# A change to a kernel

A Trainium2 kernel in raw Bass. Each change is traced through the code before it is run; then its result is given, and at the end why.

## The inputs

From the reference program:

~~~python
kernel_name = 'mk_hybrid_d2_jaxref_r8_68a1e7'
~~~

The reference program's inputs, by name, type and shape:

~~~text
L0_attn_a_x: float32 [2, 512, 256]
L0_attn_a_Wq: float32 [256, 2048]
L0_attn_a_Wk: float32 [256, 2048]
L0_attn_a_Wv: float32 [256, 2048]
L0_attn_a_Wo: float32 [2048, 256]
L0_attn_a_betas: float32 [1, 16, 1, 128]
L0_attn_b_Wq: float32 [256, 2048]
L0_attn_b_bq: float32 [2048]
L0_attn_b_Wk: float32 [256, 2048]
L0_attn_b_bk: float32 [2048]
L0_attn_b_Wv: float32 [256, 2048]
L0_attn_b_bv: float32 [2048]
L0_attn_b_Wo: float32 [2048, 256]
L0_attn_b_bo: float32 [256]
L0_ffn_gate_w: float32 [8, 256]
L0_ffn_shared_gate_w: float32 [1, 256]
L0_ffn_shared_gate_up_w: float32 [1408, 256]
L0_ffn_shared_down_w: float32 [256, 704]
L0_ffn_w13: float32 [8, 352, 256]
L0_ffn_w2: float32 [8, 256, 176]
L1_attn_a_Wq: float32 [256, 256]
L1_attn_a_bq: float32 [256]
L1_attn_a_Wk: float32 [64, 256]
L1_attn_a_bk: float32 [64]
L1_attn_a_Wv: float32 [64, 256]
L1_attn_a_bv: float32 [64]
L1_attn_a_Wo: float32 [256, 256]
L1_attn_a_bo: float32 [256]
L1_attn_b_Wq: float32 [256, 256]
L1_attn_b_Wk: float32 [256, 64]
L1_attn_b_Wv: float32 [256, 64]
L1_attn_b_Wout: float32 [256, 256]
L1_ffn_gate_w: float32 [8, 256]
L1_ffn_w1: float32 [8, 256, 352]
L1_ffn_w2: float32 [8, 176, 256]
L1_ffn_sw1: float32 [176, 256]
L1_ffn_sw2: float32 [176, 256]
L1_ffn_sw3: float32 [256, 176]
~~~

## The kernel

This version passes the check below. Parts that the changes do not touch are left out, as marked.

~~~python
from contextlib import ExitStack
import concourse.bass as bass
from concourse import mybir
ALU = mybir.AluOpType
ACT = mybir.ActivationFunctionType
AX = mybir.AxisListType
F32 = mybir.dt.float32
F32R = mybir.dt.float32r
BF16 = mybir.dt.bfloat16
U32 = mybir.dt.uint32
I32 = mybir.dt.int32
P = 128
B, S, D = 2, 512, 256
TOK = B * S
NT = TOK // P
TB = S // P
DC = D // P
HALF = 512
NHALF = TOK // HALF
LN_EPS = 1e-5
NEG = -1e30
N_EXP, TOP_K, INTER = 8, 2, 176
SHARED0, SHARED1 = 704, 176
GATES = 10
IHALF = INTER // 2
TILES = (TOK * TOP_K + N_EXP * (P - 1)) // P
SH_GATE, SH_UP, SH_DOWN = 0, DC * P, 2 * DC * P
SH_COLS = SH_DOWN + D
EXP_DOWN = 2 * DC * INTER
EXP_COLS = EXP_DOWN + 2 * D
ROWS = TOP_K * NT
XG_RING, Y_RING = 8, 4
AT_ORDER = P
AT_OWNER = AT_ORDER + 2 * N_EXP * N_EXP
AT_SLOT = AT_OWNER + TILES * N_EXP
AT_TILE = AT_SLOT + P
AT_BLOCK = AT_TILE + TILES
AT_PART = AT_BLOCK + ROWS
TABLE_COLS = AT_PART + 1 + TILES
def f32(ap):
    return ap.bitcast(F32)
def spread(ap, n):
    return ap.unsqueeze(len(ap.shape)).broadcast_to([*ap.shape, n])
def signals(n):
    return n + 1
class Chain:
    def __init__(self, engine, sem):
        self.engine, self.sem, self.n = engine, sem, 0
    def __call__(self, instruction):
        self.n += 1
        instruction.then_inc(self.sem, 1)
        self.engine.wait_ge(self.sem, self.n)
def product(pe, out, stationary, moving, first, last):
    (sh, sl), (mh, ml) = stationary, moving
    pe.matmul(out, sh, mh, start=first, stop=False, skip_group_check=True)
    pe.matmul(out, sh, ml, start=False, stop=False, skip_group_check=True)
    return pe.matmul(out, sl, mh, start=False, stop=last, skip_group_check=True)
class Semaphores:
    def __init__(self, nc, name):
        self.nc, self.name, self.all = nc, name, []
    def __call__(self, what):
        self.all.append(self.nc.alloc_semaphore(f"{self.name}_{what}"))
        return self.all[-1]
    def __enter__(self):
        return self
    def __exit__(self, *_):
        self.nc.clear_and_free_semaphores(self.all)
        self.nc.all_engine_barrier()
class Norm:
# ... lines 70 to 128 stand in the diff
            act.wait_ge(self.turned, k + 1)
            act.activation(self.res.xh[:, c, h * HALF:(h + 1) * HALF], self.banks[k],
                           ACT.Copy).then_inc(self.hi_done, 1)
def ffn_stage(nc, name, res, shared, experts, gate_w, routing, scratch, owner_is_gated, renormalise):
    n_shared = shared.shape[0]
    n_first = n_shared if n_shared < 4 else n_shared - 2
    x_rows, y_rows = scratch
    with ExitStack() as ctx:
        sem = ctx.enter_context(Semaphores(nc, name))
        sb = lambda what, shape, dt=F32: ctx.enter_context(nc.sbuf_tensor(f"{name}_{what}", shape, dt))
        banks = [ctx.enter_context(nc.psum_tensor(f"{name}_bank{i}", [P, HALF], F32)) for i in range(8)]
        acc, gate_bank, up_bank = banks[:4], (banks[4], banks[6]), (banks[5], banks[7])
        logit_bank, token_bank, rank_bank, list_bank = banks[0:2], banks[2], banks[3], banks[0]
        xt_bank, u_bank, ht_bank, y_bank = (banks[4], banks[7]), banks[5:7], banks[0:2], banks[2:4]
        norm = Norm(nc, ctx, sem, f"{name}_ln", res, [b[:] for b in banks[4:8]])
        raw = sb("raw", [P, 3, SH_COLS])
        w_hi, w_lo = sb("w_hi", [P, 3, SH_COLS], F32R), sb("w_lo", [P, 3, SH_COLS], F32R)
        e = sb("expert_w", [P, N_EXP, EXP_COLS])
        tables = sb("routing", [P, TABLE_COLS])
        order = tables[:, AT_ORDER:AT_OWNER].rearrange("p (a e f) -> p a e f", a=2, e=N_EXP)
        tile_of_expert = tables[:, AT_OWNER:AT_SLOT].rearrange("p (i e) -> p i e", e=N_EXP)
        slot_iota, tile_iota = tables[:, AT_SLOT:AT_TILE], tables[:, AT_TILE:AT_BLOCK]
        block_id, partition = tables[:, AT_BLOCK:AT_PART], tables[:, AT_PART:AT_PART + 1]
        spare_row = tables[:, AT_PART + 1:AT_PART + 1 + TILES]
        earlier, ones = sb("earlier", [P, P], BF16), sb("ones", [P, P], BF16)
        gate_raw = sb("gate_raw", [P, DC, P])
        gate_hi, gate_lo = sb("gate_hi", [P, DC, P], F32R), sb("gate_lo", [P, DC, P], F32R)
        logits_t = sb("logits_t", [P, TOK])
        logits, shifted = sb("logits", [P, NT, GATES]), sb("shifted", [P, NT, N_EXP])
        probs, row_max, row_sum = sb("probs", [P, NT, N_EXP]), sb("row_max", [P, NT]), sb("row_sum", [P, NT])
        gate_exp = sb("gate_exp", [P, NT])
        top8, at8 = sb("top8", [P, NT, 8]), sb("at8", [P, NT, 8], U32)
        at_f = sb("at_f", [P, NT, TOP_K])
        hit = sb("hit", [P, TOP_K, NT, N_EXP])
        hits = sb("hits", [P, NT, N_EXP], BF16)
        token_w = sb("token_w", [P, NT, TOP_K])
        full = sb("full", [P, N_EXP], I32)
        tiles = sb("tiles", [P, N_EXP])
        before = sb("before", [P, 2, N_EXP, N_EXP])
        base, upto = sb("base", [P, N_EXP]), sb("upto", [P, N_EXP])
        slot, mine = sb("slot", [P, NT, N_EXP]), sb("mine", [P, TOP_K, NT, N_EXP])
        position = sb("position", [P, ROWS])
        in_tile_int, in_tile, in_slot = sb("in_tile_int", [P, ROWS], I32), sb("in_tile", [P, ROWS]), sb("in_slot", [P, ROWS])
        slot_hit = sb("slot_hit", [P, ROWS, P], BF16)
        tile_hit = sb("tile_hit", [P, ROWS, 3, TILES], BF16)
        row, spare = sb("row", [P, TILES]), sb("spare", [P, TILES])
        to_row, from_row = sb("to_row", [P, TILES], I32), sb("from_row", [P, TILES], I32)
        passed, owner_f = sb("passed", [P, TILES, N_EXP]), sb("owner_f", [P, TILES])
        owner = sb("owner", [P, TILES], I32)
        silu, h_full = sb("silu", [P, NHALF, HALF]), sb("h_full", [P, NHALF, HALF])
        h_hi, h_lo = sb("h_hi", [P, 2, TOK], F32R), sb("h_lo", [P, 2, TOK], F32R)
        xg = sb("xg", [P, XG_RING, D])
        yg = sb("yg", [P, TOP_K, NT, D])
        xe = sb("xe", [P, 2, D])
        silu_e, h_e = sb("silu_e", [P, 2, INTER]), sb("h_e", [P, 2, INTER])
        he = sb("he", [P, 2, 2 * P])
        y = sb("y", [P, Y_RING, D])
        raw_loaded = [sem(f"raw_loaded{i}") for i in range(3)]
        raw_hi_done, raw_lo_done = sem("raw_hi_done"), sem("raw_lo_done")
        w_used = sem("w_used")
        tables_loaded, earlier_made = sem("tables_loaded"), sem("earlier_made")
        gate_loaded, gate_hi_done, gate_split = sem("gate_loaded"), sem("gate_hi_done"), sem("gate_split")
# ... lines 191 to 210 left out
        def _(sp):
            sp.dma_start(gate_raw[:], gate_w).then_inc(gate_loaded, 16)
# ... lines 213 to 228 left out
        def _(pool):
            norm.gpsimd(pool)
            for h in range(NHALF):
                pool.wait_ge(norm.normed, (h + 1) * TB)
                pool.dma_start(x_rows[h * HALF:(h + 1) * HALF, :].rearrange("(t p) d -> p t d", p=P),
                               norm.xn[:, h * TB:(h + 1) * TB, :]).then_inc(x_stored, 16)
# ... lines 235 to 246 left out
            pool.wait_ge(x_stored, 16 * NHALF)
# ... lines 248 to 255 left out
        def _(pe):
            def fill(bank, column, n, half):
                at = slice(half * HALF, (half + 1) * HALF)
                for c in range(DC):
                    w = slice(column + c * P, column + (c + 1) * P)
                    last = product(pe, bank[:], (w_hi[:, n % 3, w], w_lo[:, n % 3, w]),
                                   (res.xh[:, c, at], res.xl[:, c, at]), c == 0, c == DC - 1)
# ... lines 263 to 301 left out
            norm.tensor(pe)
            pe.wait_ge(gate_split, 1)
            for half in range(NHALF):
                pe.wait_ge(norm.lo_done, norm.ready(half))
                at = slice(half * HALF, (half + 1) * HALF)
                for c in range(DC):
                    last = product(pe, logit_bank[half][:], (gate_hi[:, c, :], gate_lo[:, c, :]),
                                   (res.xh[:, c, at], res.xl[:, c, at]), c == 0, c == DC - 1)
                last.then_inc(logits_ready, 1)
            pe.wait_ge(logits_copied, NHALF)
            for t in range(NT):
                last = pe.matmul(token_bank[:, t * 16:(t + 1) * 16], logits_t[:, t * P:(t + 1) * P], res.ident[:, 0:16],
# ... lines 314 to 330 left out
            def turn_x(i):
# ... lines 332 to 336 left out
                for c in range(DC):
                    last = pe.transpose(xt_bank[i % 2][:, c * P:(c + 1) * P],
                                        xg[:, i % XG_RING, c * P:(c + 1) * P], res.ident[:])
# ... lines 340 to 352 left out
            def turn_h(i):
# ... lines 354 to 358 left out
                for c in range(2):
                    last = pe.transpose(ht_bank[i % 2][0:IHALF, c * P:(c + 1) * P],
                                        h_e[:, i % 2, c * IHALF:(c + 1) * IHALF], res.ident[:])
# ... lines 362 to 412 left out
        def _(act):
# ... lines 414 to 419 left out
            act.activation(gate_hi[:], gate_raw[:], ACT.Copy).then_inc(gate_hi_done, 1)
            high(0)
            norm.scalar(act)
            for n in range(1, at_once):
                high(n)
            for half in range(NHALF):
                act.wait_ge(logits_ready, half + 1)
                act.activation(logits_t[:, half * HALF:(half + 1) * HALF], logit_bank[half][:],
# ... lines 428 to 432 left out
            def shared_run(some):
                for n in some:
                    for half in range(NHALF):
# ... lines 436 to 441 left out
                    for half in range(NHALF):
                        act.wait_ge(h_done, 2 * n + half + 1)
                        act.activation(h_hi[:, n % 2, half * HALF:(half + 1) * HALF], h_full[:, half, :],
                                       ACT.Copy).then_inc(h_hi_done, 1)
                    if 1 <= n and n + 2 < n_shared:
                        high(n + 2)
            shared_run(range(n_first))
            def x_out(i):
                act.wait_ge(xt_ready, i + 1)
                if i >= 2:
                    act.wait_ge(u_ready, i - 1)
                act.activation(xe[:, i % 2, :], xt_bank[i % 2][:, 0:D], ACT.Copy).then_inc(xe_done, 1)
            def silu_of(i):
                act.wait_ge(u_ready, i + 1)
                if i >= 2:
                    act.wait_ge(h_e_done, i - 1)
                act.activation(silu_e[:, i % 2, :], u_bank[i % 2][:, 0:INTER], ACT.Silu).then_inc(silu_e_done, 1)
            def h_out(i):
                act.wait_ge(ht_ready, i + 1)
                if i >= 2:
                    act.wait_ge(y_ready, i - 1)
                act.activation(he[0:IHALF, i % 2, :], ht_bank[i % 2][0:IHALF, 0:D], ACT.Copy).then_inc(he_done, 1)
            def y_out(i):
                act.wait_ge(y_ready, i + 1)
                if i >= Y_RING:
                    act.wait_ge(y_stored[i % Y_RING], 16 * (i // Y_RING))
                act.activation(y[:, i % Y_RING, :], y_bank[i % 2][:, 0:D], ACT.Copy).then_inc(y_done, 1)
            x_out(0)
            x_out(1)
            silu_of(0)
            x_out(2)
            silu_of(1)
            h_out(0)
            for i in range(TILES):
                if i + 3 < TILES:
                    x_out(i + 3)
                if i + 2 < TILES:
                    silu_of(i + 2)
                y_out(i)
                if i + 1 < TILES:
                    h_out(i + 1)
            shared_run(range(n_first, n_shared))
        @block.vector
        def _(dve):
            then = Chain(dve, step)
            def low(n):
                hi, lo = halves(n)
                dve.wait_ge(raw_hi_done, n + 1)
                dve.tensor_tensor(lo, raw[:, n % 3, :], f32(hi), ALU.subtract).then_inc(raw_lo_done, 1)
            def h_of(n, half):
                dve.wait_ge(silu_done, 2 * n + half + 1)
                dve.wait_ge(up_ready, 2 * n + half + 1)
                if n:
                    dve.wait_ge(h_hi_done, 2 * n + half - 1)
                    dve.wait_ge(h_lo_done, 2 * n + half - 1)
                dve.tensor_tensor(h_full[:, half, :], up_bank[half][:], silu[:, half, :], ALU.mult).then_inc(h_done, 1)
            def h_low(n, half):
                at = slice(half * HALF, (half + 1) * HALF)
                dve.wait_ge(h_hi_done, 2 * n + half + 1)
                dve.wait_ge(h_done, 2 * n + half + 1)
# ... lines 502 to 513 stand in the diff
            dve.tensor_copy(earlier[:], tables[:, 0:P]).then_inc(earlier_made, 1)
            dve.wait_ge(logits_back, 1)
            then(dve.tensor_copy(logits[:], token_bank[:, 0:NT * 16].rearrange("p (t g) -> p t g", g=16)[:, :, 0:GATES]))
            then(dve.tensor_reduce(row_max[:], logits[:, :, 0:N_EXP], AX.X, ALU.max))
            dve.tensor_tensor(shifted[:], logits[:, :, 0:N_EXP], spread(row_max[:], N_EXP),
                              ALU.subtract).then_inc(shifted_done, 1)
            dve.wait_ge(exp_done, 2 if owner_is_gated else 1)
            then(dve.tensor_reduce(row_sum[:], probs[:], AX.X, ALU.add))
            then(dve.reciprocal(row_sum[:], row_sum[:]))
            then(dve.tensor_tensor(probs[:], probs[:], spread(row_sum[:], N_EXP), ALU.mult))
            for t in range(NT):
                last = dve.max(top8[:, t, :], probs[:, t, :])
            then(last)
            for t in range(NT):
                last = dve.max_index(at8[:, t, :], top8[:, t, :], probs[:, t, :])
            then(last)
            then(dve.tensor_copy(at_f[:], at8[:, :, 0:TOP_K]))
            for k in range(TOP_K):
                last = dve.tensor_tensor(hit[:, k, :, :], res.iota[:], spread(at_f[:, :, k], N_EXP), ALU.is_equal)
            then(last)
            dve.tensor_tensor(hits[:], hit[:, 0, :, :], hit[:, 1, :, :], ALU.add).then_inc(hits_done, 1)
            h_of(0, 0)
            dve.wait_ge(ranked, 1)
            then(dve.tensor_scalar(full[:], rank_bank[:, NT * N_EXP:(NT + 1) * N_EXP], float(P - 1), None,
                                   ALU.add))
            then(dve.tensor_scalar(full[:], full[:], 7, None, ALU.logical_shift_right))
            then(dve.tensor_copy(tiles[:], full[:]))
            then(dve.tensor_tensor(before[:], order, tiles[:].unsqueeze(1).unsqueeze(1).broadcast_to([P, 2, N_EXP, N_EXP]),
                                   ALU.mult))
            then(dve.tensor_reduce(base[:], before[:, 0, :, :], AX.X, ALU.add))
            then(dve.tensor_tensor(slot[:], rank_bank[:, 0:NT * N_EXP].rearrange("p (t e) -> p t e", e=N_EXP),
                                   base[:].unsqueeze(1).broadcast_to([P, NT, N_EXP]), ALU.add))
            then(dve.tensor_tensor(mine[:], hit[:], slot[:].unsqueeze(1).broadcast_to([P, TOP_K, NT, N_EXP]), ALU.mult))
            then(dve.tensor_reduce(position[:].rearrange("p (k t) -> p k t", k=TOP_K), mine[:], AX.X, ALU.add))
            then(dve.tensor_copy(in_tile_int[:], position[:]))
            then(dve.tensor_scalar(in_tile_int[:], in_tile_int[:], 7, None, ALU.logical_shift_right))
            then(dve.tensor_copy(in_tile[:], in_tile_int[:]))
            dve.scalar_tensor_tensor(in_slot[:], in_tile[:], -float(P), position[:], ALU.mult, ALU.add)
            then(dve.tensor_tensor(tile_hit[:, :, 2, :], tile_iota.unsqueeze(1).broadcast_to([P, ROWS, TILES]),
                                   spread(in_tile[:], TILES), ALU.is_equal))
            dve.tensor_tensor(tile_hit[:, :, 0, :], tile_hit[:, :, 2, :], spread(block_id, TILES), ALU.mult)
            then(dve.tensor_scalar(tile_hit[:, :, 1, :], tile_hit[:, :, 2, :], partition, None, ALU.mult))
            for h in range(2):
                some = slice(h * ROWS // 2, (h + 1) * ROWS // 2)
                dve.tensor_tensor(slot_hit[:, some, :], slot_iota.unsqueeze(1).broadcast_to([P, ROWS // 2, P]),
                                  spread(in_slot[:, some], P), ALU.is_equal).then_inc(slot_hit_done, 1)
            h_of(0, 1)
            h_low(0, 0)
            dve.wait_ge(listed, 1)
            found = list_bank[:, 0:3 * TILES].rearrange("p (a i) -> p a i", a=3)
            then(dve.tensor_scalar(row[:], found[:, 0, :], float(P), None, ALU.mult))
            then(dve.tensor_tensor(row[:], row[:], found[:, 1, :], ALU.add))
            then(dve.tensor_tensor(spare[:], found[:, 2, :], spare_row, ALU.mult))
            then(dve.tensor_tensor(row[:], row[:], spare[:], ALU.subtract))
            then(dve.scalar_tensor_tensor(to_row[:], row[:], float(ROWS * P), spare_row, ALU.add, ALU.add))
            dve.tensor_scalar(from_row[:], to_row[:], TOK - 1, None, ALU.bitwise_and).then_inc(rows_known, 1)
            h_low(0, 1)
            then(dve.tensor_reduce(upto[:], before[:, 1, :, :], AX.X, ALU.add))
            then(dve.tensor_tensor(passed[:], tile_of_expert, upto[:].unsqueeze(1).broadcast_to([P, TILES, N_EXP]),
# ... lines 573 to 575 left out
            def shared_run(some):
                for n in some:
                    for half in range(NHALF):
                        h_of(n, half)
                    for half in range(NHALF):
# ... lines 581 to 583 left out
            def add_shared(b, run):
                dve.wait_ge(w_used, run)
                if owner_is_gated:
                    for t in (2 * b, 2 * b + 1):
                        last = dve.scalar_tensor_tensor(res.x[:, t, :], acc[b][:, t % 2 * D:(t % 2 + 1) * D], gate_exp[:, t:t + 1],
                                                        res.x[:, t, :], ALU.mult, ALU.add)
# ... lines 590 to 594 left out
            if renormalise:
# ... lines 596 to 598 left out
                then(dve.tensor_tensor(token_w[:], top8[:, :, 0:TOP_K], spread(row_sum[:], TOP_K), ALU.mult))
# ... lines 600 to 604 left out
            def h_of_tile(i):
# ... lines 606 to 608 left out
                dve.tensor_tensor(h_e[:, i % 2, :], u_bank[i % 2][:, INTER:2 * INTER], silu_e[:, i % 2, :],
                                  ALU.mult).then_inc(h_e_done, 1)
# ... lines 611 to 620 left out
            for t in range(NT):
                dve.wait_ge(y_back[t // 2], 16 * TOP_K)
                for k in range(TOP_K):
                    then(dve.scalar_tensor_tensor(res.x[:, t, :], yg[:, k, t, :], token_w[:, t, k:k + 1], res.x[:, t, :],
                                                  ALU.mult, ALU.add))
# ... lines 626 to 632 left out
def wide_stage(nc, name, res, t):
    scale = 1.0 / DH ** 0.5
    with ExitStack() as ctx:
        sem = ctx.enter_context(Semaphores(nc, name))
        sb = lambda what, shape, dt=F32: ctx.enter_context(nc.sbuf_tensor(f"{name}_{what}", shape, dt))
        banks = [ctx.enter_context(nc.psum_tensor(f"{name}_bank{i}", [P, HALF], F32)) for i in range(8)]
        acc, s_bank, t_bank, o_bank, fill_bank = banks[:2], banks[2:4], banks[4:6], banks[6], banks[7]
        ring = (*s_bank, *t_bank)
        norm = Norm(nc, ctx, sem, f"{name}_ln", res, [b[:] for b in ring])
        scratch = sb("scratch", [P, 2 * TB, HALF])
        wq_raw = scratch[:].rearrange("p (c a) n -> p c (a n)", c=DC)
        probs = scratch[:].rearrange("p (u r) n -> p u r n", u=2)
        probs_t = sb("probs_t", [P, TB, HALF])
# ... lines 646 to 663 left out
        turned, probs_t_done = sem("turned"), sem("probs_t_done")
# ... lines 665 to 711 left out
        def _(pool):
            norm.gpsimd(pool)
            def split(i, some):
                for p in some:
# ... lines 716 to 721 left out
                    pool.tensor_tensor(w_lo[:, p, :], w_raw[:, p, :], f32(w_hi[:, p, :]),
                                       ALU.subtract).then_inc(w_split[p], 1)
# ... lines 724 to 730 left out
            pool.wait_ge(norm.normed, NT)
# ... lines 732 to 737 left out
        def _(pe):
            norm.tensor(pe)
            pe.wait_ge(norm.lo_done, norm.ready(0))
# ... lines 741 to 743 left out
            def fill(i, b, kind, f, bank):
                both = lambda c, at: (res.xh[:, c, at], res.xl[:, c, at])
# ... lines 746 to 752 left out
                if kind == "q":
                    for j in range(2):
                        sub = slice((2 * f + j) * DH, (2 * f + j + 1) * DH)
                        for c in range(DC):
                            both_batches = tuple(x[:, c, :].rearrange("p (b n) -> p b n", b=B)[:, :, bass.ds(i * P, P)]
                                                 for x in (res.xh, res.xl))
# ... lines 759 to 791 left out
            def turn(h, n, u):
                if u == 2:
                    pe.wait_ge(probs_t_done, 3 * n + 1)
                for r in UNIT_ROWS[u]:
                    pe.wait_ge(probs_done, 4 * n + r + 1)
                    for j in range(r + 1):
                        at = ROW_AT[r] + j * P
                        last = pe.transpose(turned_bank(h, u)[:, at:at + P], probs[:, h % 2, r, j * P:(j + 1) * P], res.ident[:])
                last.then_inc(turned, 1)
# ... lines 801 to 846 left out
            for g, (kind, f) in enumerate(FIRST_FILLS):
                if g == 2:
                    pe.wait_ge(norm.lo_done, norm.ready(1))
# ... lines 850 to 859 left out
        def _(act):
            norm.scalar(act)
# ... lines 862 to 874 left out
            def turned_back(h, n, u):
                act.wait_ge(turned, 3 * n + u + 1)
# ... lines 877 to 914 left out
        def _(dve):
            for one in (acc_read,):
                dve.sem_inc(one, 1)
            norm.vector(dve)
            dve.wait_ge(k_hi_done, 1)
            dve.tensor_tensor(w_lo[:, 0, :], w_raw[:, 0, :], f32(w_hi[:, 0, :]), ALU.subtract).then_inc(w_split[0], 1)
            dve.wait_ge(wq_hi_done, 1)
            dve.tensor_tensor(wq_lo[:], wq_raw, f32(wq_hi[:]), ALU.subtract).then_inc(wq_split, 1)
            dve.wait_ge(bias_loaded, 32)
            dve.tensor_scalar(bq[:], bq[:], scale, None, ALU.mult).then_inc(bq_scaled, 1)
            dve.wait_ge(bq_scaled, 1)
            def evacuated(i, b, kind, f, bank):
                if kind == "q":
                    dve.wait_ge(q_ready, Q_FILLS * i + f + 1)
                    subs = slice(2 * f, 2 * f + 2)
                    for b1, to in ((0, q[:, 0, :]), (1, q_next[:])):
                        last = dve.scalar_tensor_tensor(
                            to.rearrange("p (t s) -> p s t", s=HEADS)[:, subs, :],
                            bank[:].rearrange("p (s b t) -> p s b t", s=2, b=B)[:, :, b1, :], scale,
                            spread(bq[:, subs], P), ALU.mult, ALU.add)
# ... lines 935 to 945 left out
            def normalise(h, n, u):
                for r in UNIT_ROWS[u]:
                    one = row_sum[:, 4 * h + r:4 * h + r + 1]
                    dve.wait_ge(exp_done, 4 * n + r + 1)
                    dve.reciprocal(one, one).then_inc(inverse_done, 1)
                    dve.wait_ge(inverse_done, 4 * n + r + 1)
                    mine = probs[:, h % 2, r, 0:(r + 1) * P]
                    dve.tensor_scalar(mine, mine, one, None, ALU.mult).then_inc(probs_done, 1)
# ... lines 954 to 958 left out
            def unit(i, b, more):
                U = B * i + b
                for h in range(GROUP):
# ... lines 962 to 967 left out
                    if follows:
                        row_max(*after, 0)
                        row_max(*after, 1)
                        normalise(*after, 0)
                        normalise(*after, 1)
                    next_fills(fills[0])
                    dve.wait_ge(o_hi_done, n + 1)
                    dve.tensor_tensor(o_lo[:], o_bank[:], f32(o_hi[:]), ALU.subtract).then_inc(o_lo_done, 1)
                    next_fills(fills[1])
                    if follows:
                        row_max(*after, 2)
                        normalise(*after, 2)
# ... lines 980 to 985 left out
            for u in range(3):
                normalise(0, 0, u)
# ... lines 988 to 995 left out
def causal_gqa_stage(nc, name, res, t):
    with ExitStack() as ctx:
        sem = ctx.enter_context(Semaphores(nc, name))
        sb = lambda what, shape, dt=F32: ctx.enter_context(nc.sbuf_tensor(f"{name}_{what}", shape, dt))
        banks = [ctx.enter_context(nc.psum_tensor(f"{name}_bank{i}", [P, HALF], F32)) for i in range(8)]
        acc, s_bank, t_bank, o_bank = banks[:2], banks[2:5], banks[5:7], banks[7]
        norm = Norm(nc, ctx, sem, f"{name}_ln", res, [b[:] for b in banks[2:6]])
# ... lines 1003 to 1024 left out
        turned, probs_t_done = sem("turned"), sem("probs_t_done")
# ... lines 1026 to 1048 left out
        def _(pool):
            for one in (wo_split,):
                pool.sem_inc(one, 1)
            norm.gpsimd(pool)
            def split(raw, hi, lo, hi_done, value, done):
                pool.tensor_tensor(hi, raw, res.zero[:].broadcast_to(raw.shape), ALU.add).then_inc(hi_done, 1)
                pool.wait_ge(hi_done, value)
                pool.tensor_tensor(lo, raw, f32(hi), ALU.subtract).then_inc(done, 1)
# ... lines 1057 to 1070 left out
            pool.wait_ge(norm.normed, NT)
# ... lines 1072 to 1076 left out
        def _(pe):
            for one in (o_ready, out_done,):
                pe.sem_inc(one, 1)
            norm.tensor(pe)
            pe.wait_ge(norm.lo_done, NHALF * DC)
            pe.wait_ge(kv_split, 1)
            pair = lambda hi, lo, *at: (hi[(slice(None), *at)], lo[(slice(None), *at)])
            for b in range(B):
                for c in range(DC):
                    last = product(pe, banks[2 + b][:], pair(kv_hi, kv_lo, slice((2 * c + 1) * P, (2 * c + 2) * P)),
                                   pair(res.xh, res.xl, c, slice(b * S, (b + 1) * S)), c == 0, c == DC - 1)
                last.then_inc(k_ready, 1)
            for h in range(NT // 2):
                for j in range(2):
                    for c in range(DC):
                        at = slice((2 * h + j) * P, (2 * h + j + 1) * P)
                        last = product(pe, banks[4 + h][:, j * WHOLE:(j + 1) * WHOLE], pair(res.xh, res.xl, c, at),
# ... lines 1094 to 1096 left out
            def project_q(c, b):
                U = B * c + b
                pe.wait_ge(wq_split, c + 1)
                for k in range(DC):
                    last = product(pe, o_bank[:], pair(w_hi, w_lo, slice(k * P, (k + 1) * P)),
                                   pair(res.xh, res.xl, k, slice(b * S, (b + 1) * S)), k == 0, k == DC - 1)
# ... lines 1103 to 1111 left out
            def turn(g, n, u):
                if g or u == 2:
                    pe.wait_ge(probs_t_done, 3 * n + u - 1)
                for r in UNIT_ROWS[u]:
                    pe.wait_ge(probs_done, 4 * n + r + 1)
                    for j in range(r + 1):
                        at = ROW_AT[r] + j * P
                        last = pe.transpose(t_bank[(3 * g + u) % 2][:, at:at + P], probs[:, g % 2, r, j * P:(j + 1) * P],
                                            res.ident[:])
                last.then_inc(turned, 1)
# ... lines 1122 to 1167 left out
        def _(act):
            norm.scalar(act)
# ... lines 1170 to 1184 left out
            def turned_back(g, n, u):
                act.wait_ge(turned, 3 * n + u + 1)
# ... lines 1187 to 1210 left out
        def _(dve):
            for one in (acc_read, o_lo_done,):
                dve.sem_inc(one, 1)
            norm.vector(dve)
            dve.wait_ge(loaded, 16 * 7)
            for b in range(B):
                dve.wait_ge(k_ready, b + 1)
                dve.scalar_tensor_tensor(k[:, b * S:(b + 1) * S], banks[2 + b][:], bk[:, 0:1], turn_k[:],
                                         ALU.add, ALU.mult).then_inc(k_done, 1)
            for h in range(NT // 2):
                dve.wait_ge(v_ready, h + 1)
                dve.tensor_tensor(v[:, 2 * h:2 * h + 2, :], banks[4 + h][:].rearrange("p (j n) -> p j n", n=WHOLE)[:, :, 0:P],
                                  bv[:].unsqueeze(1).broadcast_to([P, 2, P]), ALU.add).then_inc(v_done, 1)
            dve.wait_ge(k_cleared, 2)
            def rotate_q(c, b):
# ... lines 1226 to 1228 left out
                dve.scalar_tensor_tensor(q[:], o_bank[:], bq[:, bass.ds(c, 1)], turn_q[:],
                                         ALU.add, ALU.mult).then_inc(q_done, 1)
            def low_q(b, U):
                dve.wait_ge(q_hi_done, U + 1)
                dve.tensor_tensor(q_lo[:, b, :], q[:], f32(q_hi[:, b, :]), ALU.subtract).then_inc(q_lo_done, 1)
            rotate_q(0, 0)
            low_q(0, 0)
            for b in range(B):
                for g in range(KV_HEADS):
                    slot, at = slice(g * SLOT, (g + 1) * SLOT), slice(b * S, (b + 1) * S)
                    dve.wait_ge(k_hi_done, b * KV_HEADS + g + 1)
                    dve.tensor_tensor(k_lo[slot, g, at], k[slot, at], f32(k_hi[slot, g, at]),
                                      ALU.subtract).then_inc(k_lo_done, 1)
# ... lines 1242 to 1246 left out
            def normalise(g, n, u):
                for r in UNIT_ROWS[u]:
                    one = row_sum[:, 4 * g + r:4 * g + r + 1]
                    dve.wait_ge(exp_done, 4 * n + r + 1)
                    dve.reciprocal(one, one).then_inc(inverse_done, 1)
                    dve.wait_ge(inverse_done, 4 * n + r + 1)
                    mine = probs[:, g % 2, r, 0:(r + 1) * P]
                    dve.tensor_scalar(mine, mine, one, None, ALU.mult).then_inc(probs_done, 1)
# ... lines 1255 to 1259 left out
            def unit(c, b, more):
                U = B * c + b
                for g in range(KV_HEADS):
# ... lines 1263 to 1266 left out
                    normalise(g, n, 2)
                    for b1, g1 in following:
                        row_max(g1, n + 1, 1)
                        normalise(g1, n + 1, 0)
                        row_max(g1, n + 1, 2)
                        normalise(g1, n + 1, 1)
# ... lines 1273 to 1280 left out
                dve.tensor_tensor(o_lo[:], o_bank[:], f32(o_hi[:]), ALU.subtract).then_inc(o_lo_done, 1)
# ... lines 1282 to 1285 left out
            for u in range(2):
                normalise(0, 0, u)
# ... lines 1288 to 1291 left out
def rms_gqa_stage(nc, name, res, t):
    with ExitStack() as ctx:
        sem = ctx.enter_context(Semaphores(nc, name))
        sb = lambda what, shape, dt=F32: ctx.enter_context(nc.sbuf_tensor(f"{name}_{what}", shape, dt))
        banks = [ctx.enter_context(nc.psum_tensor(f"{name}_bank{i}", [P, HALF], F32)) for i in range(8)]
        acc, s_bank, o_bank, sum_bank = banks[:2], banks[2:6], banks[6], banks[7]
        v_bank = (*acc, o_bank, s_bank[2])
        norm = Norm(nc, ctx, sem, f"{name}_ln", res, [b[:] for b in s_bank])
# ... lines 1300 to 1309 left out
        power, rms = sb("power", [P, 2 * NT]), sb("rms", [P, 2, NT])
# ... lines 1311 to 1334 left out
        pair = lambda hi, lo, *at: (hi[(slice(None), *at)], lo[(slice(None), *at)])
# ... lines 1336 to 1356 left out
        def _(pool):
            norm.gpsimd(pool)
            pool.memset(power[:], -0.5).then_inc(rms_step, 1)
# ... lines 1360 to 1363 left out
            for n, f in enumerate((2, 3)):
# ... lines 1365 to 1367 left out
                pool.tensor_tensor(w_lo[:, f, :], w_raw[:, f, :], f32(w_hi[:, f, :]), ALU.subtract).then_inc(pool_split, 1)
            pool.wait_ge(sums_read, 2)
            pool.tensor_scalar(rms[:, 0, :], square_sums[:, :, 0], 1.0 / (Q_HEADS * HD), RMS_EPS, ALU.mult, ALU.add).then_inc(rms_step, 1)
            pool.tensor_scalar(rms[:, 1, :], square_sums[:, :, 1], 1.0 / (KV_HEADS * HD), RMS_EPS, ALU.mult, ALU.add).then_inc(rms_step, 1)
            pool.wait_ge(rms_step, 3)
            flat = rms[:].rearrange("p a t -> p (a t)")
            pool.tensor_tensor(flat, flat, power[:], ALU.pow).then_inc(rms_step, 1)
            pool.wait_ge(rms_step, 4)
            pool.tensor_scalar(rms[:, 0, :], rms[:, 0, :], HD ** -0.5, None, ALU.mult).then_inc(rms_done, 1)
        @block.tensor
        def _(pe):
            for one in (scores_ready, o_ready, sum_spread, out_done,):
                pe.sem_inc(one, 1)
            norm.tensor(pe)
            pe.wait_ge(norm.lo_done, NHALF * DC)
# ... lines 1383 to 1392 left out
            for m, (b, f) in enumerate(fills):
# ... lines 1394 to 1399 left out
                for c in range(DC):
                    at = slice(c * P, (c + 1) * P)
                    w = pair(w_hi, w_lo, f, at) if f < PER_KV else pair(kv_hi, kv_lo, slice((2 * c + 1) * P, (2 * c + 2) * P))
                    last = product(pe, s_bank[m % 4][:], w, pair(res.xh, res.xl, c, batch(b)), c == 0, c == DC - 1)
# ... lines 1404 to 1407 left out
            for h in range(NT // 2):
                if h == 3:
                    pe.wait_ge(fill_squared, 7)
                for j in range(2):
                    for c in range(DC):
                        at = slice((2 * h + j) * P, (2 * h + j + 1) * P)
                        last = product(pe, v_bank[h][:, j * WHOLE:(j + 1) * WHOLE], pair(res.xh, res.xl, c, at),
# ... lines 1415 to 1418 left out
            def spread(b, a, bank):
                if 2 * b + a:
                    pe.wait_ge(rms_applied, 2 * b + a)
                for j in range(TB):
                    last = pe.matmul(bank[:, j * P:(j + 1) * P], rms[:, a, b * TB + j:b * TB + j + 1].broadcast_to([P, P]),
                                     res.ident[:], start=j == 0, stop=True, skip_group_check=True)
# ... lines 1425 to 1502 left out
        def _(act):
            norm.scalar(act)
# ... lines 1505 to 1540 left out
        def _(dve):
            for one in (o_done,):
                dve.sem_inc(one, 1)
            norm.vector(dve)
            dve.wait_ge(kv_hi_done, 1)
            dve.tensor_tensor(kv_lo[:], kv_raw[:], f32(kv_hi[:]), ALU.subtract).then_inc(kv_split, 1)
            for f in range(2):
                dve.wait_ge(w_hi_done, f + 1)
                dve.tensor_tensor(w_lo[:, f, :], w_raw[:, f, :], f32(w_hi[:, f, :]), ALU.subtract).then_inc(w_split, 1)
# ... lines 1550 to 1557 left out
            def apply_rms(b, a, bank):
# ... lines 1559 to 1561 left out
                dve.tensor_tensor(scaled[:, 2 * a, :], bank[:], cos[:], ALU.mult)
                dve.tensor_tensor(scaled[:, 2 * a + 1, :], bank[:], sin[:], ALU.mult).then_inc(rms_applied, 1)
            def rotate(b, f, bank):
# ... lines 1565 to 1570 left out
                dve.tensor_tensor(turned_part[:], bank[:], scaled[:, a + 1, :], ALU.mult).then_inc(half_read, 1)
                dve.tensor_tensor(now, now, scaled[:, a, :], ALU.mult).then_inc(cos_part, 1)
# ... lines 1573 to 1575 left out
            def low_k(b):
                for g in range(KV_HEADS):
                    slot = slice(g * SLOT, (g + 1) * SLOT)
                    dve.wait_ge(k_hi_done, b * KV_HEADS + g + 1)
                    dve.tensor_tensor(k_lo[slot, g, batch(b)], qk[slot, PER_KV, batch(b)], f32(k_hi[slot, g, batch(b)]),
                                      ALU.subtract).then_inc(k_lo_done, 1)
            def split_q(b, c, G):
                dve.wait_ge(q_hi_done, G + 1)
                dve.tensor_tensor(q_lo[:], qk[:, bass.ds(c, 1), batch(b)].rearrange("p a n -> p (a n)"), f32(q_hi[:]),
                                  ALU.subtract).then_inc(q_lo_done, 1)
            def divide(G):
# ... lines 1587 to 1589 left out
                dve.tensor_tensor(o[:], o[:], o_raw[:], ALU.mult).then_inc(o_done, 1)
# ... lines 1591 to 1594 left out
                dve.tensor_tensor(o_lo[:], o[:], f32(o_hi[:]), ALU.subtract).then_inc(o_lo_done, 1)
# ... lines 1596 to 1627 left out
def recurrent_stage(nc, name, res, t):
    scale = 1.0 / DH ** 0.5
    with ExitStack() as ctx:
        sem = ctx.enter_context(Semaphores(nc, name))
        sb = lambda what, shape, dt=F32: ctx.enter_context(nc.sbuf_tensor(f"{name}_{what}", shape, dt))
        memory_bank = [ctx.enter_context(nc.psum_tensor(f"{name}_memory{b}", [P, 2, HALF], F32)) for b in range(B)]
        work = [ctx.enter_context(nc.psum_tensor(f"{name}_work{i}", [P, HALF], F32)) for i in range(4)]
# ... lines 1635 to 1637 left out
        norm = Norm(nc, ctx, sem, f"{name}_ln", res, [w[:] for w in work],
# ... lines 1639 to 1668 left out
        turned, probs_t_done, dot_ready, dot_done = sem("turned"), sem("probs_t_done"), sem("dot_ready"), sem("dot_done")
# ... lines 1670 to 1706 left out
        def _(sp):
# ... lines 1708 to 1713 left out
            def group(G, more, between):
# ... lines 1715 to 1717 left out
                between()
# ... lines 1719 to 1731 left out
            def reload():
                sp.wait_ge(norm.normed, NT)
# ... lines 1734 to 1749 left out
        def _(pool):
# ... lines 1751 to 1754 left out
            norm.gpsimd(pool)
            def split(G, part, n):
# ... lines 1757 to 1761 left out
                pool.tensor_tensor(w_lo[:, slot, :], w_raw[:, RAW[slot], :], f32(w_hi[:, slot, :]),
                                   ALU.subtract).then_inc(w_split[slot], 1)
# ... lines 1764 to 1780 left out
        def _(pe):
            for one in (turned, dot_ready, out_done,):
                pe.sem_inc(one, 1)
            norm.tensor(pe)
            pe.wait_ge(norm.lo_done, norm.ready(0))
            pe.wait_ge(mask_step, 2)
            def fill(G, m, slot, bank, ready):
                b, h = divmod(m, GROUP)
                for c in range(DC):
                    w = slice(c * WIDE + h * DH, c * WIDE + (h + 1) * DH)
                    last = product(pe, bank[:], (w_hi[:, slot, w], w_lo[:, slot, w]),
                                   (res.xh[:, c, batch(b)], res.xl[:, c, batch(b)]), c == 0, c == DC - 1)
# ... lines 1793 to 1799 left out
            def v_fill(G, j, bank):
                for c in range(DC):
                    w, at = slice(c * WIDE, (c + 1) * WIDE), slice(j * P, (j + 1) * P)
                    last = product(pe, bank[:], (res.xh[:, c, at], res.xl[:, c, at]),
                                   (w_hi[:, 1, w], w_lo[:, 1, w]), c == 0, c == DC - 1)
                last.then_inc(v_ready, 1)
            def turn_sigma_k(G, m, bank):
                pe.wait_ge(sigma_done, 2 * CHAINS * G + m + 1)
                for j in range(PAIRS):
                    at = slice(j * P, (j + 1) * P)
                    last = pe.transpose(bank[:, at], in_order[:, m, at], res.ident[:])
# ... lines 1811 to 1852 left out
            def attend(G, m):
                pe.wait_ge(probs_done, CHAINS * G + m + 1)
                pe.wait_ge(probs_t_done, signals(CHAINS * G + m))
                for j in range(TB):
                    last = pe.transpose(work[2][:, j * P:(j + 1) * P], probs[:, m % 2, j, :], res.ident[:])
                last.then_inc(turned, 1)
                b, h = divmod(m, GROUP)
# ... lines 1860 to 1865 left out
            def turn_read(G, m):
                if m >= 2:
                    pe.wait_ge(att_done, signals(2 * CHAINS * G + 2 * (m - 1)))
                for j in range(PAIRS):
                    last = pe.transpose(work[2 + m % 2][:, j * P:(j + 1) * P], read_nat[:, m, j, :], res.ident[:])
# ... lines 1871 to 1911 left out
            for m in range(CHAINS):
                if m == GROUP:
                    pe.wait_ge(norm.lo_done, norm.ready(1))
# ... lines 1915 to 1917 left out
        def _(act):
# ... lines 1919 to 1922 left out
            norm.scalar(act)
# ... lines 1924 to 1931 left out
            def exponentials(G, m):
                act.wait_ge(max_done, CHAINS * G + m + 1)
                act.wait_ge(turned, signals(CHAINS * G + max(m - 1, 0)))
# ... lines 1935 to 1938 left out
            def softmax_part(G, m):
                act.wait_ge(turned, signals(CHAINS * G + m + 1))
# ... lines 1941 to 1992 left out
        def _(dve):
# ... lines 1994 to 2002 left out
            norm.vector(dve)
# ... lines 2004 to 2011 left out
            def low_parts(G):
                for n, slot in enumerate((1, 0)):
                    dve.wait_ge(qv_hi_done, 2 * G + n + 1)
                    dve.tensor_tensor(w_lo[:, slot, :], w_raw[:, RAW[slot], :], f32(w_hi[:, slot, :]),
                                      ALU.subtract).then_inc(w_split[slot], 1)
# ... lines 2017 to 2028 left out
            def deltas(G, seg, b):
# ... lines 2030 to 2033 left out
                for h in range(GROUP):
                    m = b * GROUP + h
                    last = dve.scalar_tensor_tensor(delta[rows, m, 0:DH], retrieved[b][rows, h, 0:DH], inverse[rows, m:m + 1],
                                                    v[rows, b * TB + seg // 2, h * DH:(h + 1) * DH], ALU.mult, ALU.add)
# ... lines 2038 to 2043 left out
            def maximum(G, m):
# ... lines 2045 to 2048 left out
                dve.tensor_scalar(neg_max[:, m % 2, :], neg_max[:, m % 2, :], scale, None, ALU.mult).then_inc(max_done, 1)
            def normalise(G, m):
                dve.wait_ge(exp_done, TB * CHAINS * G + TB * (m + 1))
                dve.reciprocal(row_sum[:, m % 2, :], row_sum[:, m % 2, :]).then_inc(sum_inverse, 1)
                dve.wait_ge(sum_inverse, CHAINS * G + m + 1)
                dve.tensor_tensor(probs[:, m % 2, :, :], probs[:, m % 2, :, :], spread(row_sum[:, m % 2, :], P),
                                  ALU.mult).then_inc(probs_done, 1)
            def mix(G, m):
# ... lines 2057 to 2059 left out
                for s in range(2):
                    dve.scalar_tensor_tensor(halves(dot[:, m, :])[:, :, s, :], halves(work[2 + m % 2][:])[:, :, 1 - s, :],
                                             neg_gate[:, m % GROUP:m % GROUP + 1], halves(dot[:, m, :])[:, :, s, :],
                                             ALU.mult, ALU.add).then_inc(att_done, 1)
            def low_part(G, i):
# ... lines 2065 to 2067 left out
                dve.tensor_tensor(chain_runs(o_lo[:, i % 2]), dot_runs(i), f32(chain_runs(o_hi[:, i % 2])),
                                  ALU.subtract).then_inc(o_lo_done, 1)
            def group(G, more):
                dve.wait_ge(out_done, signals(o_parts * G))
                dve.tensor_scalar(neg_gate[:], gate[:, bass.ds(G * GROUP, GROUP)], -1.0, None, ALU.mult).then_inc(gates_done, 1)
                dve.tensor_scalar(rest_gate[:], gate[:, bass.ds(G * GROUP, GROUP)], -1.0, 1.0, ALU.mult,
# ... lines 2074 to 2083 left out
                for seg in range(SEGS):
# ... lines 2085 to 2090 left out
                    normalise(G, seg)
# ... lines 2092 to 2105 left out
                if more:
                    low_parts(G + 1)
# ... lines 2108 to 2112 left out
            for m in range(CHAINS):
                k_feature_map(0, m)
                if m == 1:
                    low_parts(0)
            k_sides(0, range(CHAINS))
            groups(dve, group)
class Residual:
    def __init__(self, nc, ctx):
        sb = lambda what, shape, dt=F32: ctx.enter_context(nc.sbuf_tensor(what, shape, dt))
        self.x = sb("x", [P, NT, D])
        self.xh, self.xl = sb("xn_t_hi", [P, DC, TOK], F32R), sb("xn_t_lo", [P, DC, TOK], F32R)
        self.ident = sb("ident", [P, P])
        self.ident_bf = sb("ident_bf", [P, P], BF16)
        self.causal = sb("causal", [P, P], BF16)
        self.zeros = sb("zeros", [P, HALF], BF16)
        self.zero = sb("zero", [P, 1])
        self.iota = sb("iota", [P, NT, N_EXP])
def load_stage(nc, res, x, consts):
    with ExitStack() as ctx:
# ... lines 2132 to 2135 left out
        def _(sp):
            sp.dma_start(res.ident[:], consts["ident"]).then_inc(loaded, 16)
# ... lines 2138 to 2141 left out
        def _(dve):
            dve.memset(res.zeros[:], 0.0).then_inc(made, 1)
            dve.wait_ge(loaded, 48)
            dve.tensor_copy(res.ident_bf[:], res.ident[:]).then_inc(made, 1)
# ... lines 2146 to 2165 left out
        res = Residual(nc, ctx)
# ... lines 2167 to 2189 left out
        at = slice(k * P, min((k + 1) * P, len(gate)))
# ... lines 2191 to 2205 left out
    at = 0
# ... lines 2207 to 2231 left out
def layout(np, i):
    w13, gu = i["L0_ffn_w13"], i["L0_ffn_shared_gate_up_w"]
    t = {
        "x": i["L0_attn_a_x"],
        "ident": np.eye(P, dtype=np.float32),
# ... lines 2237 to 2276 left out
    half = HD // 2
# ... lines 2278 to 2296 left out
~~~

## The check

Each version is built for the chip and then run in the instruction-level simulator with its race detector on. The run must end, and the outputs must be finite and agree with the reference within bounds. A version can fail by a data race, a semaphore race, a deadlock, NaN or inf, wrong values, a read of memory that it has not written, or a refusal by the build. The simulator fills memory that was never written with NaN and refuses most reads of bytes that still belong to an earlier tile. The race detector takes semaphore waits and drains, with what follows from them, as order. Queue order serves between TensorE's matmuls and transposes, except in the row-tile case below; on another engine it does not order a compute instruction's write after an earlier compute instruction's read, whatever the distance. It also counts as data races, when nothing orders them, two engines on one PSUM bank and 32-partition quadrant, reads included; two matmuls from different row tiles of one tiling mode into one bank and quadrant; and two Pool instructions in which different Q7 cores both read or both write the same 16 partitions, the cores being counted from each operand's start partition. A wait on an engine's compute instruction covers its earlier compute instructions. Most reads of SBUF or PSUM bytes last written under another tensor's name are refused, padding included.

## Change 1, to the kernel above

~~~diff
--- before.py
+++ after.py
@@ -70,59 +70,60 @@
     def __init__(self, nc, ctx, sem, name, res, banks, xn=None):
         sb = lambda what, shape: ctx.enter_context(nc.sbuf_tensor(f"{name}_{what}", shape, F32))
         self.res, self.banks = res, banks
-        self.stats, self.moments = sb("stats", [P, NT, 6]), sb("moments", [P, NT, 2])
-        self.var, self.power, self.rstd = sb("var", [P, NT]), sb("power", [P, NT]), sb("rstd", [P, NT])
+        self.stats, self.moments, self.rstd = sb("stats", [P, NT, 6]), sb("moments", [P, NT, 2]), sb("rstd", [P, NT])
         self.xn = sb("xn", [P, NT, D]) if xn is None else xn
-        self.stats_done, self.moments_done = sem("ln_stats_done"), sem("ln_moments_done")
-        self.pool_step, self.rstd_done = sem("ln_pool_step"), sem("ln_rstd_done")
+        self.stats_done, self.moments_done, self.rstd_done = sem("ln_stats_done"), sem("ln_moments_done"), sem("ln_rstd_done")
         self.normed, self.turned = sem("ln_normed"), sem("ln_turned")
         self.hi_done, self.lo_done = sem("ln_xn_hi_done"), sem("ln_xn_lo_done")
-    def vector(self, dve):
-        self.statistics(dve)
-        self.normalise(dve)
-        self.low_parts(dve)
-    def statistics(self, dve):
+    def vector(self, dve, between=None):
+        self.statistics(dve, 0)
+        self.moments_of(dve, 0)
+        self.statistics(dve, 1)
+        self.normalise(dve, 0)
+        self.moments_of(dve, 1)
+        if between is not None:
+            between()
+        self.low_parts(dve, 0)
+        self.normalise(dve, 1)
+        self.low_parts(dve, 1)
+    def statistics(self, dve, h):
         x = self.res.x
+        for t in range(h * TB, (h + 1) * TB):
+            dve.bn_stats(self.stats[:, t, :], x[:, t, :]).then_inc(self.stats_done, 1)
+    def moments_of(self, dve, h):
+        for t in range(h * TB, (h + 1) * TB):
+            dve.wait_ge(self.stats_done, t + 1)
+            dve.bn_aggr(self.moments[:, t, :], self.stats[:, t, :]).then_inc(self.moments_done, 1)
+    def gpsimd(self, pool):
         for h in range(NHALF):
-            for t in range(h * TB, (h + 1) * TB):
-                dve.bn_stats(self.stats[:, t, :], x[:, t, :]).then_inc(self.stats_done, 1)
-            for t in range(h * TB, (h + 1) * TB):
-                dve.wait_ge(self.stats_done, t + 1)
-                dve.bn_aggr(self.moments[:, t, :], self.stats[:, t, :]).then_inc(self.moments_done, 1)
-    def normalise(self, dve):
+            half = slice(h * TB, (h + 1) * TB)
+            pool.wait_ge(self.moments_done, (h + 1) * TB)
+            pool.tensor_scalar(self.rstd[:, half], self.moments[:, half, 1], LN_EPS, -0.5, ALU.add,
+                               ALU.pow).then_inc(self.rstd_done, 1)
+    def normalise(self, dve, h):
         x = self.res.x
-        for h in range(NHALF):
-            dve.wait_ge(self.rstd_done, h + 1)
-            for t in range(h * TB, (h + 1) * TB):
-                dve.tensor_scalar(self.xn[:, t, :], x[:, t, :], self.moments[:, t, 0:1], self.rstd[:, t:t + 1],
-                                  ALU.subtract, ALU.mult).then_inc(self.normed, 1)
-    def low_parts(self, dve):
-        for k in range(NHALF * DC):
-            h, c = divmod(k, DC)
-            at = slice(h * HALF, (h + 1) * HALF)
+        dve.wait_ge(self.rstd_done, h + 1)
+        for t in range(h * TB, (h + 1) * TB):
+            dve.tensor_scalar(self.xn[:, t, :], x[:, t, :], self.moments[:, t, 0:1], self.rstd[:, t:t + 1],
+                              ALU.subtract, ALU.mult).then_inc(self.normed, 1)
+    def low_parts(self, dve, h):
+        for k in range(h * DC, (h + 1) * DC):
+            c, at = k % DC, slice(h * HALF, (h + 1) * HALF)
             dve.wait_ge(self.hi_done, k + 1)
             dve.tensor_tensor(self.res.xl[:, c, at], self.banks[k], f32(self.res.xh[:, c, at]),
                               ALU.subtract).then_inc(self.lo_done, 1)
-    def gpsimd(self, pool):
-        pool.memset(self.power[:], -0.5).then_inc(self.pool_step, 1)
-        for h in range(NHALF):
-            half = slice(h * TB, (h + 1) * TB)
-            pool.wait_ge(self.moments_done, (h + 1) * TB)
-            pool.tensor_scalar(self.var[:, half], self.moments[:, half, 1], LN_EPS, None, ALU.add).then_inc(self.pool_step, 1)
-            pool.wait_ge(self.pool_step, h + 2)
-            pool.tensor_tensor(self.rstd[:, half], self.var[:, half], self.power[:, half],
-                               ALU.pow).then_inc(self.rstd_done, 1)
     @staticmethod
     def ready(half):
         return DC * (half + 1)
     def tensor(self, pe):
-        for k in range(NHALF * DC):
-            h, c = divmod(k, DC)
-            pe.wait_ge(self.normed, (h + 1) * TB)
+        for h in range(NHALF):
             for j in range(TB):
-                last = pe.transpose(self.banks[k][:, j * P:(j + 1) * P],
-                                    self.xn[:, h * TB + j, c * P:(c + 1) * P], self.res.ident[:])
-            last.then_inc(self.turned, 1)
+                pe.wait_ge(self.normed, h * TB + j + 1)
+                for c in range(DC):
+                    last = pe.transpose(self.banks[h * DC + c][:, j * P:(j + 1) * P],
+                                        self.xn[:, h * TB + j, c * P:(c + 1) * P], self.res.ident[:])
+                    if j == TB - 1:
+                        last.then_inc(self.turned, 1)
     def scalar(self, act):
         for k in range(NHALF * DC):
             h, c = divmod(k, DC)
@@ -502,12 +503,11 @@
                 dve.tensor_tensor(h_lo[:, n % 2, at], h_full[:, half, :], f32(h_hi[:, n % 2, at]),
                                   ALU.subtract).then_inc(h_lo_done, 1)
             dve.memset(ones[:], 1.0).then_inc(earlier_made, 1)
-            norm.statistics(dve)
-            dve.wait_ge(gate_hi_done, 1)
-            dve.tensor_tensor(gate_lo[:], gate_raw[:], f32(gate_hi[:]), ALU.subtract).then_inc(gate_split, 1)
-            norm.normalise(dve)
+            def split_gate():
+                dve.wait_ge(gate_hi_done, 1)
+                dve.tensor_tensor(gate_lo[:], gate_raw[:], f32(gate_hi[:]), ALU.subtract).then_inc(gate_split, 1)
+            norm.vector(dve, split_gate)
             low(0)
-            norm.low_parts(dve)
             for n in range(1, at_once):
                 low(n)
             dve.wait_ge(tables_loaded, 16)
~~~

### Trace

1. Inventory, in diff order.
 - `Norm.__init__` drops SBUF `var` and `power` and semaphore `pool_step`. It keeps `stats`, `moments`, `rstd`, `xn`.
 - `vector` gains `between` and interleaves halves 0 and 1.
 - `statistics`, `normalise` and `low_parts` take `h`; `moments_of` is split out.
 - `gpsimd` becomes one `tensor_scalar` with add then pow, per half.
 - `tensor` loops over h, j, c, waits on `normed` per tile, and increments `turned` at j == 3.
 - In the FFN stage, `split_gate` is passed as `between`, and `low(0)` moves after all low parts.

2. Names. Do printed lines still use `var`, `power` or `pool_step` of Norm? The RMS stage has its own `power` and uses `rms_step`. All printed DVE callers but the FFN's use `norm.vector(dve)`, where `between=None`. The FFN's separate calls are gone. Left-out lines are not guessed at. No dangling name is printed, and SBUF use shrinks.

3. Statistics counters. TB = 4, NT = 8. `statistics(0)` raises `stats_done` to 4, and `moments_of(0)` waits for 1, 2, 3, 4 and raises `moments_done` to 4. `statistics(1)` brings `stats_done` to 8. `moments_of(1)` waits for 5 to 8 and brings `moments_done` to 8. Each counter is raised by DVE only, in queue order. Could a wait for 4 be met by half 1's aggregation? Those increments come later on the same engine, so value 4 always means tiles 0 to 3.

4. Pool. For h = 0: `pool.wait_ge(self.moments_done, 4)`, read `moments[:, 0:4, 1]`, write `rstd[:, 0:4]`, `rstd_done` = 1. For h = 1: wait 8, columns 4:8, `rstd_done` = 2. The removed `pool_step` waits ordered memset, `var` and the pow; each of those intermediate buffers is gone, so nothing is left to order. The two Pool instructions touch different columns, and each Q7 core keeps its own 16 partitions, so no cross-core sharing arises. While Pool reads half 0, DVE runs `statistics(1)`, which writes only `stats[:, 4:8]`. `moments_of(1)` writes `moments[:, 4:8]`, disjoint from Pool's read as well.

5. Is the fused instruction legal? Operands are SBUF fp32, the output is contiguous fp32 `[P, 4]`, and both scalars are immediates. Two-op `tensor_scalar` with immediates already runs on Pool in the RMS stage (`ALU.mult, ALU.add`), and `ALU.pow` runs there through `tensor_tensor`. Pow as the second op of `tensor_scalar` on Pool is a new combination. The Trainium skill does not say whether it is allowed or refused. The arithmetic is (variance + 1e-5) to the power -0.5, the same value as before. The printed lines show no obstacle, yet this remains a residual risk.

6. `normalise(0)`. It waits `rstd_done` >= 1. That follows Pool's wait on `moments_done` 4, so both `moments[:, 0:4, 0]`, written by DVE itself, and `rstd[:, 0:4]` are ordered by semaphores. The Vector page of the Trainium skill warns that a same-engine read after write needs a semaphore; the round trip through Pool supplies it. Tile 4 in `normalise(1)` needs `rstd_done` 2, which follows `moments_done` 8. Closed the same way.

7. PE. For h = 0, j = 0, `wait_ge(normed, 1)`, then transposes into banks 0 and 1, columns 0:128. At j = 2 it waits 3 and fills 256:384. At j = 3 it waits 4, fills 384:512 of bank 0 and sets `turned` = 1, then bank 1 and `turned` = 2. For h = 1, waits are 5 to 8; banks 2 and 3 give `turned` 3 and 4. `normed` t+1 means exactly tile t written, because DVE normalises in order. Does a transpose's flag clearing across interleaved banks matter? The PSUM page says clearing touches bits, not data, and nothing accumulates here. Every column keeps its transpose.

8. Bank conflicts. ACT reads bank k after `turned` >= k+1. At `turned` 1, PE writes bank 1 only; it never returns to bank 0 within the norm. At `turned` 3, PE writes bank 3. DVE reads bank k after `hi_done` k+1, so after ACT has finished it. With `low_parts(0)` now early, DVE reads banks 0 and 1 before PE writes banks 2 and 3, which waits for `normed` 5 from `normalise(1)`; they are distinct banks as well. In every stage the list has four separate banks, such as `banks[4:8]` or `ring`.

9. `low_parts`. h = 0 gives k = 0, 1 with c = 0, 1 and columns 0:512; h = 1 gives k = 2, 3 with c = 0, 1 and columns 512:1024. `lo_done` reaches 2 then 4, matching `ready(0)` = 2 and `ready(1)` = 4.

10. Deadlock. DVE at `low_parts(0)` waits `hi_done` 1, from ACT on `turned` 1, from PE on `normed` 4, already issued by `normalise(0)`. None of these needs half 1. In the FFN, `split_gate` waits `gate_hi_done`, which ACT issues before `high(0)` and `norm.scalar`, from a DMA load. DVE's `low(0)` waits `raw_hi_done` 1, also before `norm.scalar`. `high(1)` and `high(2)` go to other thirds of the ring of three. PE waits `gate_split` after `norm.tensor`, whose last `normed` 8 comes from DVE without any PE gate product. No cycle.

11. Does anything lean on the old order, where `lo_done` >= 2 implied all eight tiles normalised? PE consumers first finish `norm.tensor`, whose final wait is `normed` >= 8. ACT's norm part waits `turned` 4, which implies the same. DVE work follows `norm.vector` in the queue. Could the recurrent stage's passed `xn` storage be overwritten early? `turned` values 2 and 4 still cover all reads of half 0 and of everything. The old values 1 and 3 covered only c = 0, as now.

12. FFN users. `pool.wait_ge(norm.normed, 4)` precedes the store of `xn[:, 0:4]`, then 8 for the rest. `gate_lo` is written once, before `gate_split`, from ACT-ordered `gate_hi`. Both hold.

13. Weighing. The riskiest new access is DVE's early read of PSUM banks 0 and 1 after PE's per-tile transposes; `hi_done`, `turned` and the separate banks 2 and 3 close it. The fused pow on Pool is the only open point, on legality alone. The forecast is that the version passes.

Verdict before the run: it passes the check (chance of passing: 87 in 100).

### Result

The version was refused by the build.

~~~text
AssertionError: tensor_scalar on nc.gpsimd: op0=add and op1=pow must each be one of bypass, add, subtract, mult, max, min, is_equal, is_gt, is_ge, is_le, is_lt, the Pool engine's TENSOR_SCALAR op set (neuron-cc: NCC_IXCG966 "Instruction engine check failed (Pool)"; a bit-vector op pair is a Vector-engine-only form there, NCC_IBIR766). not_equal and the bit-vector ops run on nc.vector.tensor_scalar; divide, pow, mod and abs_max on neither engine's tensor_scalar
  line 2174, in build_program: recurrent_stage(nc, name, res, t)
  line 1749, in recurrent_stage: @block.gpsimd
  line 1755, in _: norm.gpsimd(pool)
  line 101, in gpsimd: pool.tensor_scalar(self.rstd[:, half], self.moments[:, half, 1], LN_EPS, -0.5, ALU.add,
~~~

## Trying a fix

The message rejects the Pool `tensor_scalar` in `Norm.gpsimd`, reached first from `recurrent_stage`, for `op1=pow`; `add` is in the permitted set. Change 1 set this off by fusing the add of `LN_EPS` with the power -0.5. Step 5 named the combination as an open risk but expected it to build. The replaced code raised to the power with `tensor_tensor`, as the RMS stage still does. A repair in that form has to supply a tensor of -0.5, a `tensor_scalar` with add alone, and a wait or an explicit drain before the pow reads both. The result of the add can stay in `rstd`, so `var` remains dropped, and one `[P, TB]` `power` serves both halves. `Norm.gpsimd` is shared, so this one place mends all stages; no other printed `tensor_scalar` uses pow.

~~~diff
--- before.py
+++ after.py
@@ -72,4 +72,5 @@
         self.res, self.banks = res, banks
         self.stats, self.moments, self.rstd = sb("stats", [P, NT, 6]), sb("moments", [P, NT, 2]), sb("rstd", [P, NT])
+        self.power, self.pool_step = sb("power", [P, TB]), sem("ln_pool_step")
         self.xn = sb("xn", [P, NT, D]) if xn is None else xn
         self.stats_done, self.moments_done, self.rstd_done = sem("ln_stats_done"), sem("ln_moments_done"), sem("ln_rstd_done")
@@ -96,9 +97,11 @@
             dve.bn_aggr(self.moments[:, t, :], self.stats[:, t, :]).then_inc(self.moments_done, 1)
     def gpsimd(self, pool):
+        pool.memset(self.power[:], -0.5).then_inc(self.pool_step, 1)
         for h in range(NHALF):
             half = slice(h * TB, (h + 1) * TB)
             pool.wait_ge(self.moments_done, (h + 1) * TB)
-            pool.tensor_scalar(self.rstd[:, half], self.moments[:, half, 1], LN_EPS, -0.5, ALU.add,
-                               ALU.pow).then_inc(self.rstd_done, 1)
+            pool.tensor_scalar(self.rstd[:, half], self.moments[:, half, 1], LN_EPS, None, ALU.add).then_inc(self.pool_step, 1)
+            pool.wait_ge(self.pool_step, h + 2)
+            pool.tensor_tensor(self.rstd[:, half], self.rstd[:, half], self.power[:], ALU.pow).then_inc(self.rstd_done, 1)
     def normalise(self, dve, h):
         x = self.res.x
~~~

The memset and the add of half 0 bring `pool_step` to 2, the add of half 1 to 3, matching the waits `h + 2`. DVE reads `rstd` only after the pow raises `rstd_done`. The in-place pow has the form of the RMS stage. `power` is 16 bytes per partition, less than the two removed buffers, and the semaphore count returns to its old value. The remaining risk is a fault in the new interleaving that the refusal hid; the printed waits cover it. Chance of passing: 91 in 100.

The patched version passed the check.

The run confirms that the build accepts the add and the pow as separate Pool instructions, and that the in-place use of `rstd` and the shared `[P, TB]` `power` are ordered for the check; the patched version was not run on a chip. The patch cures the fault for the check. It gives up the fused instruction and its freedom from `pool_step`, and keeps the interleaved halves and the per-tile waits.

## Why change 1 failed

The deciding rule comes from the build message: an ALU op that `tensor_tensor` takes on Pool is not thereby allowed in `tensor_scalar`, whose two ops are each checked against a set of its own, and `pow` is not in that set. The message adds that `pow` is in neither engine's `tensor_scalar`, so moving the fused instruction to the Vector engine would not make it legal. Before the change, `Norm.gpsimd` kept within it by giving `tensor_scalar` only the add and raising `var` to the `power` tile with `tensor_tensor`. Values, shapes and counts play no part.

On a chip. The build refuses this version, so no program exists and nothing reaches a chip.

The trace in hindsight. Step 5 went wrong. It asked whether the instruction is legal and found the exact combination new, then ended with "The printed lines show no obstacle, yet this remains a residual risk". It combined two separate precedents: `ALU.mult, ALU.add` in a `tensor_scalar`, and `ALU.pow` in a `tensor_tensor`. Neither shows that `tensor_scalar` accepts `pow`. The printed code gave a hint: the old Norm and the RMS stage both memset a whole `power` tile to -0.5 and use `tensor_tensor`, although an immediate would save a buffer and a wait. That pattern suggests a limit, though it does not prove one. Step 13 repeated the open point but ranked the PSUM reads as the riskier place.

Step 11 also errs in a detail: "The old values 1 and 3 covered only c = 0, as now". In the new loop, `turned` 1 follows tiles 0 to 2 of c = 1 as well as all of c = 0, and `turned` 3 does the same for half 1. The step's conclusion about the `xn` storage does not depend on it, since it rests on the values 2 and 4. The patched version passed with the new interleaving in place, so the check found no second fault there.

To carry over. When a change gives a `tensor_scalar` a new ALU op, by fusing a Pool `tensor_tensor` into it or otherwise, check each ALU op against the set allowed for that instruction on that engine; the same op in `tensor_tensor` is no evidence. A spare constant tile such as `power`, used where an immediate looks simpler, is a reason to suspect such a limit.
